# A change to a kernel

A Trainium2 kernel in raw Bass. Each change is traced through the code before it is run; then its result is given, and at the end why.

## The inputs

From the reference program:

~~~python
kernel_name = 'mk_flamingo_gated_d1_seqx_r8_f5e131'
~~~

The reference program's inputs, by name, type and shape:

~~~text
x: float32 [32, 100, 256]
ctx_2048: float32 [32, 1444, 256]
mask_BxS2_ik0: int32 [32, 1444]
g_xattn: float32 [1]
g_ffn: float32 [1]
L0_xattn_Wq: float32 [256, 256]
L0_xattn_bq: float32 [256]
L0_xattn_Wk: float32 [256, 256]
L0_xattn_bk: float32 [256]
L0_xattn_Wv: float32 [256, 256]
L0_xattn_bv: float32 [256]
L0_xattn_Wo: float32 [256, 256]
L0_xattn_bo: float32 [256]
L0_xattn_ln_gamma: float32 [256]
L0_xattn_ln_beta: float32 [256]
L0_xattn_residual_scale: float32 []
L0_ffn_router_w: float32 [8, 256]
L0_ffn_gate_w: float32 [8, 176, 256]
L0_ffn_up_w: float32 [8, 176, 256]
L0_ffn_down_w: float32 [8, 256, 176]
~~~

## The kernel

This version passes the check below. Parts that the changes do not touch are left out, as marked.

~~~python
from contextlib import ExitStack
import numpy as np
import concourse.bass as bass
from concourse import mybir
F32 = mybir.dt.float32
F32R = mybir.dt.float32r
I32 = mybir.dt.int32
ALU = mybir.AluOpType
ACT = mybir.ActivationFunctionType
AX_X = mybir.AxisListType.X
P = 128
B, S, T, D = 32, 100, 1444, 256
H, HD = 16, 16
E, I = 8, 176
EPS_LN = 1e-5
EPS_PROBS = 1e-8
SCORE_CLIP = 50.0
RES_SCALE_MAX = 0.3
EXP_HI = float(np.exp(np.float64(SCORE_CLIP)))
EXP_LO = float(np.exp(np.float64(-SCORE_CLIP)))
KC = D // P
TOK = B * S
NT = TOK // P
BT = 5
NBLK = NT // BT
CPB = 4
CHUNK = T // CPB
CW = CHUNK + 1
KEYS = [121, 120, 120]
KOFF = [0, 121, 241]
NKT = len(KEYS)
G, HG = 4, 4
GR = HG * HD
UPC = 2 * NKT
UPB = UPC * CPB
NCH = B * CPB
# ... lines 37 to 43 stand in the diff
NDN = NF * D // PIECE
NPIECE = NGU + NDN
LOADS = 4
DEPTH = 9
DELTA_ROOT, X1_ROOT = 4, 6
FIRST_PIECE = 3
def build(nc, x, ctx_t, mask_t, g_xattn, g_ffn, wq, bq, wk, bk, wv, bv, wo, bo, gamma, beta, rs, router,
          w_ffn, out):
    top = ExitStack()
    def sem(name):
        return top.enter_context(nc.semaphore(name))
    def sb(stack, name, shape, dt=F32):
        return stack.enter_context(nc.sbuf_tensor(name, shape, dt))
    with top:
        ps = top.enter_context(nc.psum_tensor("ps", [P, 8, 512], F32))
        psf = ps[:].rearrange("p b n -> p (b n)")
        x_all = sb(top, "x_all", [P, NT, D])
        qc = sb(top, "qc", [P, G, TOK])
        ident = sb(top, "ident", [P, P])
        wo_sb = sb(top, "wo_sb", [P, KC, D])
        gam = sb(top, "gam", [P, D])
        bet = sb(top, "bet", [P, D])
        bo_sb = sb(top, "bo_sb", [P, D])
        bv_sb = sb(top, "bv_sb", [P, D])
        bq_sb = sb(top, "bq_sb", [P, G])
        bk_sb = sb(top, "bk_sb", [P, KC])
        rw_sb = sb(top, "rw_sb", [P, KC, E])
# ... lines 71 to 93 stand in the diff
        m_bias = sb(attn, "m_bias", [P, NKT, NCH])
        w_raw = sb(attn, "w_raw", [P, KC, D])
        w_raw2 = sb(attn, "w_raw2", [P, KC, D])
        w_raw3 = sb(attn, "w_raw3", [P, KC, D])
        wk_p = sb(attn, "wk_p", [P, 2, KC, D], F32R)
# ... lines 99 to 116 stand in the diff
        xts = sb(ffn, "xts", [P, 2, KC, P])
        w_p = sb(ffn, "w_p", [P, 2, NPIECE, PIECE], F32R)
        outp = ExitStack()
        w_in = sb(outp, "w_in", [P, NPIECE, PIECE])
        stg = sb(outp, "stg", [P, 2, G, P])
        ctxn = sb(outp, "ctxn", [P, 2, D])
        ctxt = sb(outp, "ctxt", [P, 2, KC, P])
        dlt = sb(outp, "dlt", [P, 2, D])
        zed = sb(outp, "zed", [P, 2, D])
# ... lines 126 to 132 left out
        actt_p = sb(ffn, "actt_p", [P, 2, NF, P], F32R)
        act = sb(ffn, "act", [P, 2, NF * P])
        xs_p = sb(ffn, "xs_p", [P, 2, 2, KC, P], F32R)
        sil = sb(ffn, "sil", [P, 3, I])
        y_out = sb(ffn, "y_out", [P, 2, D])
        r_a = sb(ffn, "r_a", [P, NT, E])
        r_b = sb(ffn, "r_b", [P, NT, E])
# ... lines 140 to 145 stand in the diff
        hst_lo = sem("hst_lo")
        wq_split = sem("wq_split")
        q_projected = sem("q_projected")
        q_stored = sem("q_stored")
        w_split = sem("w_split")
        mask_ready = sem("mask_ready")
        pads_set = sem("pads_set")
# ... lines 153 to 160 left out
        pool_chain = sem("pool_chain")
# ... lines 162 to 209 left out
        def tps(kc, lo, n):
            return psf[:, kc * 1024 + lo:kc * 1024 + lo + n]
        def qps(g, half):
            return ps[:, 4 + 2 * (g % 2) + half, 0:BT * P // 2]
        def kps(m):
            return ps[:, m, 0:CW]
        vps = ps[:, 2, 0:D]
        ctx_ps = ps[:, 3, 0:G * S]
        def sps(u):
            return ps[:, 4 + 2 * (u % 2):6 + 2 * (u % 2), 0:HG * S]
# ... lines 220 to 224 left out
        block = top.enter_context(nc.Block())
        def gu_w(p, kc, e):
            return w_p[:, p, 0:NGU].rearrange("p n w -> p (n w)")[:, (kc * E + e) * 2 * I:(kc * E + e + 1) * 2 * I]
        def dn_w(p, f):
            return w_p[:, p, NGU:NPIECE].rearrange("p n w -> p (n w)")[:, f * D:(f + 1) * D]
        def tile_steps(eng, step):
            start = DEPTH + 2
            stop = start + (NT - start) // 2 * 2
# ... lines 233 to 237 left out
            for t in range(stop, NT + DEPTH):
                step(t, t % 2)
        def exists(i):
            return not isinstance(i, int) or 0 <= i < NT
# ... lines 242 to 246 left out
            return one(w_p[:, part], k)
        def piece_of_step(t, slot):
            if slot != FIRST_PIECE % 2:
                return None
            if not isinstance(t, int):
                return ((t - FIRST_PIECE) // 2)
            k = (t - FIRST_PIECE) // 2
# ... lines 254 to 276 stand in the diff
                load_chunk(0, c)
            with sp.Fori(1, B) as b:
                for c in range(CPB):
                    sp.wait_ge(at_split, b * 2 * CPB + 2 * (c - 1))
                    load_chunk(b, c)
            sp.wait_ge(ctx_saved, B)
            for k in range(LOADS):
                n = NPIECE // LOADS
                sp.dma_start(w_in[:, k * n:(k + 1) * n], w_ffn[:, k * n:(k + 1) * n]).then_inc(w_loaded[k], 16)
            def store(i, slot):
                sp.wait_ge(y_ready, i + 1)
                dst = out[i * P:(i + 1) * P, :] if isinstance(i, int) else out[bass.ds(i * P, P), :]
                sp.dma_start(dst, y_out[:, slot, :]).then_inc(y_stored[slot], 16)
            with sp.Fori(0, NT // 2) as r:
                store(r * 2, 0)
                store(r * 2 + 1, 1)
            store(NT - 1, 0)
            sp.wait_ge(y_stored[0], 16 * (NT // 2 + 1))
            sp.wait_ge(y_stored[1], 16 * (NT // 2))
        @block.gpsimd
        def _(pool):
            nc.gpsimd.memset(ident[:], 1.0).then_inc(pool_chain, 1)
            nc.gpsimd.memset(head_mask[:], 1.0).then_inc(pool_chain, 1)
            pool.wait_ge(pool_chain, 2)
            nc.gpsimd.affine_select(out=ident[:], in_=ident[:], compare_op=ALU.is_equal, fill=0.0, base=0,
                                    pattern=[[-1, P]], channel_multiplier=1).then_inc(consts_made, 1)
            for half in range(2):
                w = head_mask[half * GR:(half + 1) * GR]
                nc.gpsimd.affine_select(out=w, in_=w, compare_op=ALU.is_ge, fill=0.0, base=0,
                                        pattern=[[-HD, HG], [0, S]], channel_multiplier=1).then_inc(pool_chain, 1)
                pool.wait_ge(pool_chain, 3 + 2 * half)
# ... lines 308 to 313 stand in the diff
                    k = b * (2 * G) + BASE + 2 * g
                    q = qc[:, g, b * S:(b + 1) * S] if isinstance(b, int) else qc[:, g, bass.ds(b * S, S)]
                    hi = qbd[:, slot, 0, g] if isinstance(b, int) else \
                        qbd[:, bass.ds(slot, 1), 0, g].rearrange("p o h s -> p (o h) s")
                    lo = qbd[:, slot, 1, g] if isinstance(b, int) else \
                        qbd[:, bass.ds(slot, 1), 1, g].rearrange("p o h s -> p (o h) s")
                    prod = qprod[:, g % 2]
                    nc.gpsimd.tensor_tensor(prod, q.unsqueeze(1).to_broadcast([P, HG, S]), head_mask[:],
                                            ALU.mult).then_inc(pool_chain, 1)
                    pool.wait_ge(pool_chain, k + 1)
# ... lines 324 to 336 stand in the diff
                lo = 0 if exists(t - DELTA_ROOT) else 1
                hi = 2 if exists(t - X1_ROOT) else 1
                if lo >= hi:
                    return
                if lo == 0:
                    pool.wait_ge(delta_var, t - DELTA_ROOT + 1)
                    used(pool, x1_ready, t - DELTA_ROOT - 1)
                if hi == 2:
                    pool.wait_ge(x1_var, t - X1_ROOT + 1)
                    used(pool, xn_ready, t - X1_ROOT - 1)
                nc.gpsimd.tensor_tensor(var_eps[:, slot, lo:hi], mv[:, slot, lo:hi, 1],
                                        eps_ln[:].to_broadcast([P, hi - lo]), ALU.add).then_inc(vars_widened, 1)
                pool.wait_ge(vars_widened, t - DELTA_ROOT + 1)
                nc.gpsimd.tensor_tensor(rstds[:, slot, lo:hi], var_eps[:, slot, lo:hi],
                                        minus_half[:].to_broadcast([P, hi - lo]), ALU.pow).then_inc(roots_ready, 1)
            def split_low(k):
                pool.wait_ge(w_hi, k + 1)
                nc.gpsimd.tensor_tensor(piece(1, k), one(w_in, k), piece(0, k).bitcast(F32),
                                        ALU.subtract).then_inc(w_lo, 1)
            def step(t, slot):
                roots(t, slot)
# ... lines 358 to 360 left out
            pool.wait_ge(ctx_saved, B)
            tile_steps(pool, step)
        @block.vector
        def _(dve):
            n_chain = [0]
            def linked(ins):
# ... lines 367 to 430 stand in the diff
                if not (isinstance(g, int) and g < 2):
                    dve.wait_ge(v_projected, NKT * (g - 1))
                dve.tensor_copy(at_p[:, s, 0, :, 0:CHUNK], at_raw[:, s]).then_inc(at_split, 1)
            def split_lo(g, c):
                s = c % 2
                dve.wait_ge(at_split, g * 2 + 1)
                dve.tensor_tensor(at_p[:, s, 1, :, 0:CHUNK], at_raw[:, s], at_p[:, s, 0, :, 0:CHUNK].bitcast(F32),
                                  ALU.subtract).then_inc(at_split, 1)
            def key_lo(g, c, m):
                for h in range(2):
                    grp = 2 * m + h
                    dve.wait_ge(k_hi, g * G + grp + 1)
                    dve.scalar_tensor_tensor(out=kt_p[GR:P, c % 2, grp, :], in0=kps(m)[h * GR:(h + 1) * GR],
                                             scalar=bk_sb[h * GR:(h + 1) * GR, m:m + 1],
                                             in1=kt_p[0:GR, c % 2, grp, :].bitcast(F32),
                                             op0=ALU.add, op1=ALU.subtract).then_inc(k_lo, 1)
            def value_tile(g, c, t):
                dve.wait_ge(v_projected, g * NKT + t + 1)
                if not (isinstance(g, int) and g < 2):
                    dve.wait_ge(pv_done, (g - 2) * UPC + 2 * t + 2)
                n = KEYS[t]
                dve.tensor_tensor(v_sb[0:n, c % 2, t, :, 0:HD], vps[0:n].rearrange("p (h d) -> p h d", h=H),
                                  bv_sb[0:n].rearrange("p (h d) -> p h d", h=H), ALU.add).then_inc(v_ready, 1)
            def clip(U, u):
                dve.wait_ge(exped, U + 1)
                n = KEYS[(u % UPC) // 2]
                e = ex[0:n, u % NE]
                dve.tensor_scalar(e, e, EXP_LO, EXP_HI, ALU.max, ALU.min).then_inc(clipped, 1)
            def attend(b, last_batch):
                for u in range(UPB):
# ... lines 461 to 466 left out
                    if v == 3 and more:
                        value_tile(g + 1, c + 1, 1)
                    if v < 2 and more:
                        key_lo(g + 1, c + 1, v)
                    if not (last_batch and c >= CPB - 2):
                        if v == 2:
# ... lines 473 to 481 stand in the diff
                value_tile(0, 0, t)
            attend(0, False)
            with dve.Fori(1, B - 1) as b:
                attend(b, False)
            attend(B - 1, True)
            def eps_times_sum(i, slot):
                dve.wait_ge(stage_transposed, i + 1)
                dve.tensor_scalar(den[:, 0, slot], sums(slot), EPS_PROBS, None, ALU.mult).then_inc(eps_sums, 1)
            def sums(slot):
                return ps[:, slot].rearrange("p (h c) -> p h c", c=32)[:, :, HD]
            def denominator(i, slot):
                dve.wait_ge(eps_sums, i + 1)
                dve.tensor_tensor(den[:, 1, slot], sums(slot), den[:, 0, slot], ALU.add).then_inc(den_ready, 1)
            def factor(i, slot):
                dve.wait_ge(den_ready, i + 1)
                dve.reciprocal(den[:, 2, slot], den[:, 1, slot]).then_inc(recip_ready, 1)
            def norm_ctx(i, slot):
                dve.wait_ge(recip_ready, i + 1)
                used(dve, ctxn_transposed, i - 1)
                dve.tensor_tensor(ctxn[:, slot].rearrange("p (h d) -> p h d", h=H),
                                  ps[:, slot].rearrange("p (h c) -> p h c", c=32)[:, :, 0:HD],
                                  den[:, 2, slot].unsqueeze(2).to_broadcast([P, H, HD]), ALU.mult
                                  ).then_inc(ctx_normed, 1)
            def stats_of_delta(i, slot):
                dve.wait_ge(delta_ready, i + 1)
                dve.bn_stats(st_d[:, slot], dlt[:, slot]).then_inc(delta_stats, 1)
            def var_of_delta(i, slot):
# ... lines 509 to 512 left out
                dve.bn_aggr(mv[:, slot, 0], st_d[:, slot]).then_inc(delta_var, 1)
            def centre_delta(i, slot):
                dve.wait_ge(delta_var, i + 1)
                dve.scalar_tensor_tensor(out=zed[:, slot], in0=dlt[:, slot], scalar=mv[:, slot, 0, 0:1], in1=gam[:],
                                         op0=ALU.subtract, op1=ALU.mult).then_inc(zed_ready, 1)
            def first_residual(i, slot):
                dve.wait_ge(zed_ready, i + 1)
                dve.wait_ge(roots_ready, i + 1)
                dve.wait_ge(beta_added, NT)
                dve.scalar_tensor_tensor(out=one(x_all, i), in0=zed[:, slot], scalar=rstds[:, slot, 0:1],
                                         in1=one(x_all, i), op0=ALU.mult, op1=ALU.add).then_inc(x1_ready, 1)
            def stats_of_x1(i, slot):
                dve.wait_ge(x1_ready, i + 1)
                dve.nop(nofuse=True)
                dve.bn_stats(st_x[:, slot], one(x_all, i)).then_inc(x1_stats, 1)
            def var_of_x1(i, slot):
# ... lines 529 to 532 left out
                dve.bn_aggr(mv[:, slot, 1], st_x[:, slot]).then_inc(x1_var, 1)
            def norm_x1(i, slot):
                dve.wait_ge(roots_ready, i + X1_ROOT - DELTA_ROOT + 1)
                used(dve, xn_transposed, i - 1)
                dve.tensor_scalar(xn[:, slot], one(x_all, i), mv[:, slot, 1, 0:1], rstds[:, slot, 1:2],
                                  ALU.subtract, ALU.mult).then_inc(xn_ready, 1)
            def keep_logits(i, slot):
                dve.wait_ge(logits_done, i + 1)
                dve.tensor_copy(one(lg, i), ps[:, 6 + slot, D:D + E]).then_inc(logits_kept, 1)
# ... lines 542 to 549 left out
            dve.wait_ge(logits_kept, NT)
            dve.wait_ge(w_lo, NPIECE)
            def input_lo(i, slot):
                dve.wait_ge(xs_hi, i + 1)
                dve.tensor_tensor(xs_p[:, slot, 1], tile_cols(qc[:, 2:4], i), xs_p[:, slot, 0].bitcast(F32),
                                  ALU.subtract).then_inc(xs_lo, 1)
            input_lo(0, 0)
            for e in range(E):
                dve.memset(iota_e[:, :, e:e + 1], float(e))
            m1, m2, first_e, wgt = (r_m[:, q] for q in range(4))
            def wide(m):
                return m.unsqueeze(2).to_broadcast([P, NT, E])
            linked(dve.tensor_reduce(m1, lg[:], AX_X, ALU.max))
            linked(dve.tensor_tensor(r_a[:], lg[:], wide(m1), ALU.not_equal))
            linked(dve.scalar_tensor_tensor(out=r_b[:], in0=r_a[:], scalar=float(E), in1=iota_e[:], op0=ALU.mult,
                                            op1=ALU.add))
            linked(dve.tensor_reduce(first_e, r_b[:], AX_X, ALU.min))
            linked(dve.tensor_tensor(r_a[:], iota_e[:], wide(first_e), ALU.is_equal))
            linked(dve.scalar_tensor_tensor(out=r_b[:], in0=r_a[:], scalar=-3.0e38, in1=lg[:], op0=ALU.mult,
                                            op1=ALU.add))
            linked(dve.tensor_reduce(m2, r_b[:], AX_X, ALU.max))
            linked(dve.tensor_tensor(first_e, m2, m1, ALU.subtract))
            dve.tensor_copy(m2, first_e).then_inc(gap_ready, 1)
            dve.wait_ge(gap_exped, 1)
            linked(dve.tensor_scalar(wgt, wgt, 1.0, None, ALU.add))
            linked(dve.reciprocal(wgt, wgt))
            dve.tensor_tensor(lg[:], r_a[:], wide(wgt), ALU.mult).then_inc(combine_ready, 1)
            dve.wait_ge(combine_ready, 1)
            def hidden(i, slot, e):
# ... lines 579 to 581 left out
                dve.scalar_tensor_tensor(out=act[:, slot, e * I:(e + 1) * I], in0=sil[:, e % 2], scalar=col,
                                         in1=gu_ps(e)[:, I:2 * I], op0=ALU.mult, op1=ALU.mult).then_inc(act_ready, 1)
            def hidden_lo(i, q):
                n = min(4, NF - 4 * q)
                dve.wait_ge(actt_hi, i * 3 + q + 1)
                dve.tensor_tensor(actt_p[:, 1, 4 * q:4 * q + n].rearrange("p f n -> p (f n)"), ps[:, 2 + q, 0:n * P],
                                  actt_p[:, 0, 4 * q:4 * q + n].rearrange("p f n -> p (f n)").bitcast(F32),
                                  ALU.subtract).then_inc(actt_lo, 1)
            def finish(i, slot):
# ... lines 591 to 596 left out
                dve.scalar_tensor_tensor(out=y_out[:, slot], in0=ps[:, 5, 0:D], scalar=tg[:, 1:2], in1=one(x_all, i),
                                         op0=ALU.mult, op1=ALU.add).then_inc(y_ready, 1)
# ... lines 599 to 609 left out
            expert_tile(1, 1, True, True)
            with dve.Fori(1, NT // 2) as r:
                expert_tile(r * 2, 0, True, True)
                expert_tile(r * 2 + 1, 1, True, True)
            expert_tile(NT - 1, 0, True, False)
            for q in range(3):
                hidden_lo(NT - 1, q)
# ... lines 617 to 640 stand in the diff
                ac.wait_ge(k_projected, g * 2 + m + 1)
                if not (isinstance(g, int) and g < 2):
                    ac.wait_ge(scored, g * UPC - UPC)
                for h in range(2):
                    ac.activation(kt_p[0:GR, c % 2, 2 * m + h, :], kps(m)[h * GR:(h + 1) * GR], ACT.Identity,
                                  bias=bk_sb[h * GR:(h + 1) * GR, m:m + 1]).then_inc(k_hi, 1)
            def column(tab, n, t, g):
                return tab[0:n, t, g:g + 1] if isinstance(g, int) else tab[0:n, t, bass.ds(g, 1)]
            def expo(b, u, g):
                n, t = KEYS[(u % UPC) // 2], (u % UPC) // 2
# ... lines 651 to 655 left out
                ac.activation(ex[0:n, u % NE], sps(u)[0:n], ACT.Exp, bias=column(m_bias, n, t, g),
                              scale=column(m_scale, n, t, g)).then_inc(exped, 1)
            def save_ctx(b):
                ac.wait_ge(pv_done, b * UPB + UPB)
                ac.wait_ge(q_built, b * G + G)
                dst = qc[:, :, b * S:(b + 1) * S] if isinstance(b, int) else qc[:, :, bass.ds(b * S, S)]
                ac.copy(dst, ctx_ps.rearrange("p (g s) -> p g s", g=G)).then_inc(ctx_saved, 1)
# ... lines 663 to 678 left out
            def stage(i, slot):
# ... lines 680 to 682 left out
                ac.copy(stg[:, slot], tile_cols(qc, i)).then_inc(staged, 1)
            def transposed_ctx(i, slot):
                ac.wait_ge(ctxn_transposed, i + 1)
                used(ac, o_projected, i - 1)
                ac.copy(ctxt[:, slot].rearrange("p k n -> p (k n)"), ps[:, 2 + slot, 0:D]).then_inc(ctxt_ready, 1)
            def scaled_delta(i, slot):
                ac.wait_ge(o_projected, i + 1)
                used(ac, zed_ready, i - 1)
                ac.activation(dlt[:, slot], ps[:, 4 + slot, 0:D], ACT.Copy, scale=rsc[:, 0:1]
                              ).then_inc(delta_ready, 1)
            def transposed_xn(i, slot):
                ac.wait_ge(xn_transposed, i + 1)
                used(ac, logits_done, i - 1)
                src = ps[:, 6 + slot, 0:D].rearrange("p (k n) -> p k n", k=KC)
                ac.copy(xts[:, slot], src).then_inc(xts_ready, 1)
                ac.copy(tile_cols(qc[:, 2:4], i), src).then_inc(xt_kept, 1)
            def split_high(k):
                if isinstance(k, int):
                    ac.wait_ge(w_loaded[k * LOADS // NPIECE], 16)
                ac.copy(piece(0, k), one(w_in, k)).then_inc(w_hi, 1)
# ... lines 703 to 719 left out
            ac.wait_ge(xt_kept, NT)
            def input_hi(i, slot):
                if not (isinstance(i, int) and i < 2):
                    ac.wait_ge(gu_done, i * E - E)
                src = qc[:, 2:4, i * P:(i + 1) * P] if isinstance(i, int) else qc[:, 2:4, bass.ds(i * P, P)]
                ac.copy(xs_p[:, slot, 0], src).then_inc(xs_hi, 1)
# ... lines 726 to 730 left out
            def hidden_hi(i, q):
# ... lines 732 to 735 left out
                ac.copy(actt_p[:, 0, 4 * q:4 * q + n].rearrange("p f n -> p (f n)"), ps[:, 2 + q, 0:n * P]
# ... lines 737 to 749 left out
            with ac.Fori(1, NT // 2) as r:
                expert_tile(r * 2, 0, True, True)
                expert_tile(r * 2 + 1, 1, True, True)
            expert_tile(NT - 1, 0, True, False)
            for q in range(3):
                hidden_hi(NT - 1, q)
        @block.tensor
        def _(pe):
            def parts(dst, lhs, rhs, rounds):
                last = None
                todo = [(k, a, b) for k in range(rounds) for a, b in ((0, 0), (0, 1), (1, 0))]
                for q, (k, a, b) in enumerate(todo):
# ... lines 762 to 777 stand in the diff
                        pe.wait_ge(q_stored, n - 1)
                    for half in range(2):
# ... lines 780 to 790 stand in the diff
                if not (isinstance(g, int) and g < 1):
                    pe.wait_ge(k_lo, g * G - G + 2 * m + 2)
                s = c % 2
                parts(kps(m), lambda p, kc: wk_p[:, p, kc, m * P:(m + 1) * P], lambda p, kc: at_p[:, s, p, kc, :],
                      KC).then_inc(k_projected, 1)
            def project_values(g, c, t):
                if not (isinstance(g, int) and g * NKT + t < 1):
                    pe.wait_ge(v_ready, g * NKT + t)
                s, o, n = c % 2, KOFF[t], KEYS[t]
                parts(vps[0:n], lambda p, kc: at_p[:, s, p, kc, o:o + n], lambda p, kc: wv_p[:, p, kc, :],
                      KC).then_inc(v_projected, 1)
            def scores(b, u, g):
                v = u % UPC
                t, half = v // 2, v % 2
                o, n = KOFF[t], KEYS[t]
# ... lines 806 to 808 left out
                if t == 0:
                    pe.wait_ge(k_lo, g * G + 2 * half + 2)
                if u == 0:
                    pe.wait_ge(q_built, b * G + G)
                last = None
                for h in range(2):
                    grp = 2 * half + h
                    for part in range(2):
                        q = qbd[:, b % 2, part, grp] if isinstance(b, int) else \
                            qbd[:, bass.ds(b % 2, 1), part, grp].rearrange("p o h s -> p (o h) s")
                        last = pe.matmul(sps(u)[0:n, h], kt_p[:, (u // UPC) % 2, grp, o:o + n],
                                         q, start=part == 0, stop=part == 1)
                last.then_inc(scored, 1)
            def weigh_values(b, u):
                v = u % UPC
                c, t, half = u // UPC, v // 2, v % 2
                n = KEYS[t]
                U = b * UPB + u
                pe.wait_ge(clipped, U + 1)
                if half == 0:
                    pe.wait_ge(v_ready, (b * CPB + c) * NKT + t + 1)
                if u == 0 and not (isinstance(b, int) and b == 0):
                    pe.wait_ge(ctx_saved, b)
                last = None
                for q in range(2 * HG):
                    h = 2 * HG * half + q
                    s, j = h // HG, h % HG
                    last = pe.matmul(ctx_ps[32 * j:32 * j + VW, s * S:(s + 1) * S], v_sb[0:n, c % 2, t, h, :],
                                     ex[0:n, u % NE, q // HG, j * S:(j + 1) * S],
                                     start=u == 0 and s == 0, stop=u >= UPB - 2 and s == 2 * half + 1,
                                     skip_group_check=True)
                last.then_inc(pv_done, 1)
# ... lines 841 to 852 left out
                            if w >= 0:
                                weigh_values(b, w)
                            elif not first_batch:
                                weigh_values(b - 1, w + UPB)
                    if v == 3 and more:
                        project_values(g + 1, c + 1, 1)
            project_keys(0, 0, 0)
# ... lines 860 to 865 stand in the diff
            attend(B - 1, False, True)
            for u in range(UPB - LAG + 1, UPB):
                weigh_values(B - 1, u)
            pe.wait_ge(params_loaded, 16 * NPARAM)
            def transpose_stage(i, slot):
                pe.wait_ge(staged, i + 1)
                used(pe, ctx_normed, i - 1)
                for g in range(G):
                    last = pe.transpose(ps[:, slot, g * P:(g + 1) * P], stg[:, slot, g], ident[:])
                last.then_inc(stage_transposed, 1)
            def transpose_ctx(i, slot):
                pe.wait_ge(ctx_normed, i + 1)
                used(pe, ctxt_ready, i - 1)
                for kc in range(KC):
                    last = pe.transpose(ps[:, 2 + slot, kc * P:(kc + 1) * P], ctxn[:, slot, kc * P:(kc + 1) * P],
                                        ident[:])
                last.then_inc(ctxn_transposed, 1)
            def project_ctx(i, slot):
                pe.wait_ge(ctxt_ready, i + 1)
                used(pe, delta_ready, i - 1)
                dst = ps[:, 4 + slot, 0:D]
                for kc in range(KC):
                    pe.matmul(dst, ctxt[:, slot, kc], wo_sb[:, kc], start=kc == 0, stop=False)
                pe.matmul(dst, ident[:], bo_sb[:], start=False, stop=True).then_inc(o_projected, 1)
            def transpose_xn(i, slot):
                pe.wait_ge(xn_ready, i + 1)
                used(pe, logits_kept, i - 1)
                for kc in range(KC):
                    last = pe.transpose(ps[:, 6 + slot, kc * P:(kc + 1) * P], xn[:, slot, kc * P:(kc + 1) * P],
                                        ident[:])
                last.then_inc(xn_transposed, 1)
            def logits(i, slot):
                pe.wait_ge(xts_ready, i + 1)
                pe.wait_ge(xt_kept, i + 1)
                for kc in range(KC):
                    last = pe.matmul(ps[:, 6 + slot, D:D + E], xts[:, slot, kc], rw_sb[:, kc], start=kc == 0,
                                     stop=kc == KC - 1)
                last.then_inc(logits_done, 1)
# ... lines 904 to 909 left out
            pe.wait_ge(xt_kept, NT)
            pe.wait_ge(logits_kept, NT)
            pe.wait_ge(w_lo, NPIECE)
            def gate_up(i, slot, e):
                if not (isinstance(i, int) and i == 0 and e < 4):
                    pe.wait_ge(act_ready, i * E + e - 3)
                parts(gu_ps(e)[:, 0:2 * I], lambda p, kc: xs_p[:, slot, p, kc, :],
                      lambda p, kc: gu_w(p, kc, e), KC).then_inc(gu_done, 1)
            def transpose_hidden(i, slot, q):
# ... lines 919 to 923 left out
                for f in range(4 * q, 4 * q + n):
                    last = pe.transpose(ps[:, 2 + q, (f % 4) * P:(f % 4 + 1) * P], act[:, slot, f * P:(f + 1) * P],
                                        ident[:])
                last.then_inc(act_transposed, 1)
            def down_proj(i):
# ... lines 929 to 931 left out
                parts(ps[:, 5, 0:D], lambda p, f: actt_p[:, p, f, :], dn_w,
# ... lines 933 to 943 left out
            with pe.Fori(1, NT // 2) as r:
                expert_tile(r * 2, 0, True)
                expert_tile(r * 2 + 1, 1, True)
            expert_tile(NT - 1, 0, True)
            for q in range(3):
                transpose_hidden(NT - 1, 0, q)
            down_proj(NT - 1)
def kernel(x, ctx_2048, mask_BxS2_ik0, g_xattn, g_ffn, L0_xattn_Wq, L0_xattn_bq, L0_xattn_Wk, L0_xattn_bk,
# ... lines 952 to 955 left out
    def lay(a):
        return np.ascontiguousarray(a)
    def weight(w):
        w = np.asarray(w)
        return lay(w.T.reshape(KC, P, w.shape[0]).transpose(1, 0, 2))
    def experts_in(w):
        return np.asarray(w).transpose(2, 0, 1).reshape(KC, P, E, I).transpose(1, 0, 2, 3)
    gate_up = np.concatenate([experts_in(L0_ffn_gate_w), experts_in(L0_ffn_up_w)], axis=3)
    down = np.asarray(L0_ffn_down_w).transpose(0, 2, 1).reshape(NF, P, D).transpose(1, 0, 2)
    bq = np.asarray(L0_xattn_bq).reshape(G, GR)
    data = {
        "x": lay(np.asarray(x).reshape(TOK, D)),
        "ctx_t": lay(np.asarray(ctx_2048).reshape(NCH, CHUNK, KC, P).transpose(0, 3, 2, 1)),
        "mask_t": lay(np.asarray(mask_BxS2_ik0).reshape(NCH, CHUNK).T),
        "g_xattn": lay(np.asarray(g_xattn).reshape(1)),
        "g_ffn": lay(np.asarray(g_ffn).reshape(1)),
        "wq": weight(L0_xattn_Wq),
        "bq": lay(np.concatenate([bq, bq], axis=1).T),
        "wk": weight(L0_xattn_Wk),
        "bk": lay(np.asarray(L0_xattn_bk).reshape(KC, P).T),
        "wv": weight(L0_xattn_Wv),
        "bv": lay(L0_xattn_bv),
        "wo": weight(L0_xattn_Wo),
        "bo": lay(L0_xattn_bo),
        "gamma": lay(L0_xattn_ln_gamma),
        "beta": lay(L0_xattn_ln_beta),
        "rs": lay(np.asarray(L0_xattn_residual_scale).reshape(1)),
        "router": weight(L0_ffn_router_w),
        "w_ffn": lay(np.concatenate([gate_up.reshape(P, -1), down.reshape(P, -1)], axis=1).reshape(P, NPIECE, PIECE)),
# ... lines 985 to 988 left out
    out = nc.dram_tensor("out", (TOK, D), F32, kind="ExternalOutput").ap()
    build(nc, *args, out)
    r = run_bass_kernel_spmd(nc, [data], core_ids=[0])
    return r.results[0]["out"].reshape(B, S, D)
~~~

## The check

Each version is built for the chip and then run in the instruction-level simulator with its race detector on. The run must end, and the outputs must be finite and agree with the reference within bounds. A version can fail by a data race, a semaphore race, a deadlock, NaN or inf, wrong values, a read of memory that it has not written, or a refusal by the build. The simulator fills memory that was never written with NaN and refuses most reads of bytes that still belong to an earlier tile. The race detector takes semaphore waits and drains, with what follows from them, as order. Queue order serves between TensorE's matmuls and transposes, except in the row-tile case below; on another engine it does not order a compute instruction's write after an earlier compute instruction's read, whatever the distance. It also counts as data races, when nothing orders them, two engines on one PSUM bank and 32-partition quadrant, reads included; two matmuls from different row tiles of one tiling mode into one bank and quadrant; and two Pool instructions in which different Q7 cores both read or both write the same 16 partitions, the cores being counted from each operand's start partition. A wait on an engine's compute instruction covers its earlier compute instructions. Most reads of SBUF or PSUM bytes last written under another tensor's name are refused, padding included.

## Change 1, to the kernel above

~~~diff
--- before.py
+++ after.py
@@ -37,7 +37,7 @@
 NE = 4
 LAG = 3
 VW = HD + 1
-NPARAM = 11 + 3 + NKT
+NPARAM = 10 + 3 + NKT
 NF = E * I // P
 PIECE = 4 * I
 NGU = KC * E * 2 * I // PIECE
@@ -71,23 +71,17 @@
         scal = sb(top, "scal", [P, 3])
         tg = sb(top, "tg", [P, 2])
         rsc = sb(top, "rsc", [P, 1])
-        stats = sb(top, "stats", [P, NT, 6])
-        mean = sb(top, "mean", [P, NT])
-        var = sb(top, "var", [P, NT])
-        tmp_s = sb(top, "tmp_s", [P, 2, NT])
-        rstd = sb(top, "rstd", [P, NT])
         eps_ln = sb(top, "eps_ln", [P, 1])
         minus_half = sb(top, "minus_half", [P, 1])
         lg = sb(top, "lg", [P, NT, E])
         params_loaded = sem("params_loaded")
+        wq_loaded = sem("wq_loaded")
         x_loaded = [sem(f"x_loaded{k}") for k in range(NBLK)]
         consts_made = sem("consts_made")
         chain = sem("chain")
-        std_ready = sem("std_ready")
         gates_ready = sem("gates_ready")
         gates_applied = sem("gates_applied")
         rsc_ready = sem("rsc_ready")
-        var_ready = sem("var_ready")
         attn = ExitStack()
         mask_i = sb(attn, "mask_i", [P, NKT, NCH], I32)
         m_scale = sb(attn, "m_scale", [P, NKT, NCH])
@@ -99,18 +93,22 @@
         wv_p = sb(attn, "wv_p", [P, 2, KC, D], F32R)
         head_mask = sb(attn, "head_mask", [P, HG, S])
         zeros = sb(attn, "zeros", [P, 512])
+        at_raw = sb(attn, "at_raw", [P, 2, KC, CHUNK])
+        at_p = sb(attn, "at_p", [P, 2, 2, KC, CW], F32R)
+        qbd = sb(attn, "qbd", [P, 2, 2, G, HG, S], F32R)
+        qprod = sb(attn, "qprod", [P, 2, HG, S])
         first = ExitStack()
         wq_p = sb(first, "wq_p", [P, 2, KC, G, 2, GR], F32R)
-        hs = sb(first, "hs", [P, BT, D])
-        hst_p = sb(first, "hst_p", [P, 2, KC, BT * P], F32R)
+        hs = sb(first, "hs", [P, 2, BT, D])
+        hst_p = sb(first, "hst_p", [P, 2, 2, KC, BT * P], F32R)
+        stats = sb(first, "stats", [P, NT, 6])
+        mv_in = sb(first, "mv_in", [P, NT, 2])
+        var_in = sb(first, "var_in", [P, NT])
+        rstd = sb(first, "rstd", [P, NT])
         first.close()
-        at_raw = sb(attn, "at_raw", [P, 2, KC, CHUNK])
-        at_p = sb(attn, "at_p", [P, 2, 2, KC, CW], F32R)
         kt_p = sb(attn, "kt_p", [P, 2, G, CW], F32R)
         v_sb = sb(attn, "v_sb", [P, 2, NKT, H, VW])
         ex = sb(attn, "ex", [P, NE, 2, HG * S])
-        qbd = sb(attn, "qbd", [P, 2, 2, G, HG, S], F32R)
-        qprod = sb(attn, "qprod", [P, 2, HG, S])
         attn.close()
         ffn = ExitStack()
         xn = sb(ffn, "xn", [P, 2, D])
@@ -140,6 +138,11 @@
         iota_e = sb(ffn, "iota_e", [P, NT, E])
         r_m = sb(ffn, "r_m", [P, 4, NT])
         ffn.close()
+        x_stats = sem("x_stats")
+        x_var = sem("x_var")
+        x_var_eps = sem("x_var_eps")
+        x_rstd = sem("x_rstd")
+        eps_set = sem("eps_set")
         hs_ready = sem("hs_ready")
         hs_transposed = sem("hs_transposed")
         hst_hi = sem("hst_hi")
@@ -254,23 +257,23 @@
             return k if 0 <= k < NPIECE else None
         @block.sync
         def _(sp):
-            for k in range(NBLK):
+            def load_x(k):
                 sp.dma_start(x_all[:, k * BT:(k + 1) * BT, :],
                              x.rearrange("(n p) d -> p n d", p=P)[:, k * BT:(k + 1) * BT, :]).then_inc(x_loaded[k], 16)
-            plain = [(w_raw, wq), (w_raw2, wk), (w_raw3, wv), (wo_sb, wo), (bq_sb, bq), (bk_sb, bk), (rw_sb, router)]
-            for dst, src in plain:
+            load_x(0)
+            load_x(1)
+            sp.dma_start(w_raw[:], wq).then_inc(wq_loaded, 16)
+            load_x(2)
+            for dst, src in ((w_raw2, wk), (w_raw3, wv)):
                 sp.dma_start(dst[:], src).then_inc(params_loaded, 16)
-            for dst, src in ((bv_sb, bv), (bo_sb, bo), (gam, gamma), (bet, beta)):
-                sp.dma_start(dst[:], src.partition_broadcast(P)).then_inc(params_loaded, 16)
-            for k, src in enumerate((g_xattn, g_ffn, rs)):
-                sp.dma_start(scal[:, k:k + 1], src.partition_broadcast(P)).then_inc(params_loaded, 16)
+            load_x(3)
+            load_x(4)
             for t in range(NKT):
                 sp.dma_start(mask_i[0:KEYS[t], t, :], mask_t[KOFF[t]:KOFF[t] + KEYS[t], :]).then_inc(params_loaded, 16)
             def load_chunk(b, c):
                 sp.dma_start(at_raw[:, c % 2], ctx_t[b * CPB + c] if isinstance(b, int)
                              else ctx_t[bass.ds(b * CPB + c, 1)].rearrange("o p k n -> (o p) k n")
                              ).then_inc(at_loaded[c % 2], 16)
-            sp.wait_ge(q_stored, G * NBLK)
             for c in range(CPB):
                 if c >= 2:
                     sp.wait_ge(at_split, 2 * (c - 1))
@@ -308,6 +311,15 @@
                 nc.gpsimd.affine_select(out=w, in_=w, compare_op=ALU.is_ge, fill=0.0, base=HD - 1,
                                         pattern=[[HD, HG], [0, S]], channel_multiplier=-1).then_inc(pool_chain, 1)
             pool.wait_ge(pool_chain, 6)
+            pool.wait_ge(eps_set, 2)
+            for k in range(NBLK):
+                tiles = slice(k * BT, (k + 1) * BT)
+                pool.wait_ge(x_var, (k + 1) * BT)
+                nc.gpsimd.tensor_tensor(var_in[:, tiles], mv_in[:, tiles, 1], eps_ln[:].to_broadcast([P, BT]), ALU.add
+                                        ).then_inc(x_var_eps, 1)
+                pool.wait_ge(x_var_eps, k + 1)
+                nc.gpsimd.tensor_tensor(rstd[:, tiles], var_in[:, tiles], minus_half[:].to_broadcast([P, BT]), ALU.pow
+                                        ).then_inc(x_rstd, 1)
             BASE = 6
             def build_q(b, slot):
                 for g in range(G):
@@ -324,13 +336,15 @@
                     nc.gpsimd.tensor_copy(hi, prod).then_inc(pool_chain, 1)
                     pool.wait_ge(pool_chain, k + 2)
                     nc.gpsimd.tensor_tensor(lo, prod, hi.bitcast(F32), ALU.subtract).then_inc(q_built, 1)
-            pool.wait_ge(q_stored, G * NBLK)
+            pool.wait_ge(q_stored, G)
             build_q(0, 0)
             build_q(1, 1)
             pool.wait_ge(gates_applied, 2)
+            pool.wait_ge(hs_ready, NT)
             with pool.Fori(0, NT) as i:
                 nc.gpsimd.tensor_tensor(one(x_all, i), one(x_all, i), bet[:], ALU.add).then_inc(beta_added, 1)
             with pool.Fori(2, B) as b:
+                pool.wait_ge(q_stored, G * NBLK)
                 pool.wait_ge(scored, b * UPB - UPB)
                 build_q(b, b % 2)
             def roots(t, slot):
@@ -367,64 +381,58 @@
                 n_chain[0] += 1
                 ins.then_inc(chain, 1)
                 dve.wait_ge(chain, n_chain[0])
-            def mean_and_var():
-                linked(dve.tensor_tensor(mean[:], stats[:, :, 1], stats[:, :, 4], ALU.add))
-                linked(dve.tensor_scalar(mean[:], mean[:], 0.5, None, ALU.mult))
-                linked(dve.tensor_tensor(tmp_s[:, 0], stats[:, :, 1], stats[:, :, 4], ALU.subtract))
-                linked(dve.scalar_tensor_tensor(out=tmp_s[:, 1], in0=tmp_s[:, 0], scalar=0.25, in1=tmp_s[:, 0],
-                                                op0=ALU.mult, op1=ALU.mult))
-                linked(dve.tensor_tensor(tmp_s[:, 0], stats[:, :, 2], stats[:, :, 5], ALU.add))
-                dve.scalar_tensor_tensor(out=var[:], in0=tmp_s[:, 0], scalar=1.0 / D, in1=tmp_s[:, 1],
-                                         op0=ALU.mult, op1=ALU.add).then_inc(var_ready, 1)
-            dve.memset(minus_half[:], -0.5).then_inc(pads_set, 1)
-            dve.memset(eps_ln[:], EPS_LN).then_inc(var_ready, 1)
+            dve.memset(minus_half[:], -0.5).then_inc(eps_set, 1)
+            dve.memset(eps_ln[:], EPS_LN).then_inc(eps_set, 1)
             dve.memset(zeros[:], 0.0).then_inc(pads_set, 1)
-            for k in range(NBLK):
+            dve.memset(at_p[:, :, :, :, CHUNK:CW].bitcast(F32), 0.0).then_inc(pads_set, 1)
+            def x_moments(k):
                 dve.wait_ge(x_loaded[k], 16)
+                for n in range(k * BT, (k + 1) * BT):
+                    dve.bn_stats(stats[:, n, :], x_all[:, n, :]).then_inc(x_stats, 1)
+                for n in range(k * BT, (k + 1) * BT):
+                    dve.wait_ge(x_stats, n + 1)
+                    dve.bn_aggr(mv_in[:, n, :], stats[:, n, :]).then_inc(x_var, 1)
+            def norm_x(k):
+                dve.wait_ge(x_rstd, k + 1)
+                if k >= 2:
+                    dve.wait_ge(hs_transposed, k - 1)
                 for j in range(BT):
                     n = k * BT + j
-                    last = dve.bn_stats(stats[:, n, :], x_all[:, n, :])
-            linked(last)
-            mean_and_var()
-            dve.wait_ge(params_loaded, 16 * NPARAM)
-            raw_g = w_raw[:].rearrange("p k (g c) -> p k g c", g=G)
-            for twin in range(2):
-                dve.tensor_copy(wq_p[:, 0, :, :, twin, :], raw_g).then_inc(wq_split, 1)
-            dve.wait_ge(wq_split, 2)
-            for twin in range(2):
-                for kc in range(KC):
-                    dve.tensor_tensor(wq_p[:, 1, kc, :, twin, :], raw_g[:, kc], wq_p[:, 0, kc, :, twin, :].bitcast(F32),
-                                      ALU.subtract).then_inc(wq_split, 1)
-            dve.tensor_copy(wk_p[:, 0], w_raw2[:]).then_inc(w_split, 1)
-            dve.tensor_copy(wv_p[:, 0], w_raw3[:]).then_inc(w_split, 1)
-            dve.wait_ge(w_split, 2)
-            dve.tensor_tensor(wk_p[:, 1], w_raw2[:], wk_p[:, 0].bitcast(F32), ALU.subtract).then_inc(w_split, 1)
-            dve.tensor_tensor(wv_p[:, 1], w_raw3[:], wv_p[:, 0].bitcast(F32), ALU.subtract).then_inc(w_split, 1)
-            inv = 1.0 / float(np.sqrt(HD))
-            for t in range(NKT):
-                linked(dve.tensor_scalar(m_scale[0:KEYS[t], t], mask_i[0:KEYS[t], t], 0.5, inv, ALU.is_gt, ALU.mult))
-                dve.tensor_scalar(m_bias[0:KEYS[t], t], m_scale[0:KEYS[t], t], SCORE_CLIP / inv, -SCORE_CLIP,
-                                  ALU.mult, ALU.add).then_inc(mask_ready, 1)
-            dve.wait_ge(gates_ready, 2)
-            dve.tensor_scalar(rsc[:], scal[:, 2:3], 0.0, RES_SCALE_MAX, ALU.max, ALU.min).then_inc(rsc_ready, 1)
-            for v in (gam, bet):
-                dve.tensor_scalar(v[:], v[:], tg[:, 0:1], None, ALU.mult).then_inc(gates_applied, 1)
-            dve.wait_ge(std_ready, 1)
-            linked(dve.reciprocal(rstd[:], rstd[:]))
-            for k in range(NBLK):
-                for j in range(BT):
-                    n = k * BT + j
-                    if k >= 1:
-                        dve.wait_ge(hs_transposed, k)
-                    dve.tensor_scalar(hs[:, j, :], x_all[:, n, :], mean[:, n:n + 1], rstd[:, n:n + 1],
+                    dve.tensor_scalar(hs[:, k % 2, j, :], x_all[:, n, :], mv_in[:, n, 0:1], rstd[:, n:n + 1],
                                       ALU.subtract, ALU.mult).then_inc(hs_ready, 1)
+            def normed_lo(k):
                 for kc in range(KC):
                     dve.wait_ge(hst_hi, KC * k + kc + 1)
-                    dve.tensor_tensor(hst_p[:, 1, kc], tps(kc, 0, BT * P), hst_p[:, 0, kc].bitcast(F32),
+                    dve.tensor_tensor(hst_p[:, k % 2, 1, kc], tps(kc, 0, BT * P), hst_p[:, k % 2, 0, kc].bitcast(F32),
                                       ALU.subtract).then_inc(hst_lo, 1)
-            dve.wait_ge(q_stored, G * NBLK)
-            dve.memset(v_sb[:, :, :, :, HD:VW], 1.0).then_inc(pads_set, 1)
-            dve.memset(at_p[:, :, :, :, CHUNK:CW].bitcast(F32), 0.0).then_inc(pads_set, 1)
+            def split_query_weights():
+                dve.wait_ge(wq_loaded, 16)
+                raw_g = w_raw[:].rearrange("p k (g c) -> p k g c", g=G)
+                for twin in range(2):
+                    dve.tensor_copy(wq_p[:, 0, :, :, twin, :], raw_g).then_inc(wq_split, 1)
+                dve.wait_ge(wq_split, 2)
+                for twin in range(2):
+                    for kc in range(KC):
+                        dve.tensor_tensor(wq_p[:, 1, kc, :, twin, :], raw_g[:, kc],
+                                          wq_p[:, 0, kc, :, twin, :].bitcast(F32), ALU.subtract).then_inc(wq_split, 1)
+            def split_key_value_weights():
+                dve.tensor_copy(wk_p[:, 0], w_raw2[:]).then_inc(w_split, 1)
+                dve.tensor_copy(wv_p[:, 0], w_raw3[:]).then_inc(w_split, 1)
+                dve.wait_ge(w_split, 2)
+                dve.tensor_tensor(wk_p[:, 1], w_raw2[:], wk_p[:, 0].bitcast(F32), ALU.subtract).then_inc(w_split, 1)
+                dve.tensor_tensor(wv_p[:, 1], w_raw3[:], wv_p[:, 0].bitcast(F32), ALU.subtract).then_inc(w_split, 1)
+            def make_masks():
+                inv = 1.0 / float(np.sqrt(HD))
+                for t in range(NKT):
+                    linked(dve.tensor_scalar(m_scale[0:KEYS[t], t], mask_i[0:KEYS[t], t], 0.5, inv, ALU.is_gt,
+                                             ALU.mult))
+                    dve.tensor_scalar(m_bias[0:KEYS[t], t], m_scale[0:KEYS[t], t], SCORE_CLIP / inv, -SCORE_CLIP,
+                                      ALU.mult, ALU.add).then_inc(mask_ready, 1)
+            def apply_gates():
+                dve.wait_ge(gates_ready, 2)
+                dve.tensor_scalar(rsc[:], scal[:, 2:3], 0.0, RES_SCALE_MAX, ALU.max, ALU.min).then_inc(rsc_ready, 1)
+                for v in (gam, bet):
+                    dve.tensor_scalar(v[:], v[:], tg[:, 0:1], None, ALU.mult).then_inc(gates_applied, 1)
             def split_hi(g, c):
                 s = c % 2
                 dve.wait_ge(at_loaded[s], (g - s) * 8 + 16)
@@ -473,9 +481,31 @@
                             split_hi(g + 2, c)
                         if v == 4:
                             split_lo(g + 2, c)
+            x_moments(0)
+            x_moments(1)
+            norm_x(0)
+            split_query_weights()
+            x_moments(2)
+            normed_lo(0)
+            norm_x(1)
+            dve.wait_ge(params_loaded, 16 * NPARAM)
+            split_key_value_weights()
+            x_moments(3)
+            norm_x(2)
+            normed_lo(1)
+            make_masks()
+            apply_gates()
+            x_moments(4)
+            norm_x(3)
+            normed_lo(2)
+            norm_x(4)
+            normed_lo(3)
             for g in range(2):
                 split_hi(g, g)
                 split_lo(g, g)
+            normed_lo(4)
+            dve.wait_ge(q_stored, G * NBLK)
+            dve.memset(v_sb[:, :, :, :, HD:VW], 1.0).then_inc(pads_set, 1)
             key_lo(0, 0, 0)
             key_lo(0, 0, 1)
             for t in range(NKT):
@@ -617,24 +647,32 @@
             finish(NT - 1, 0)
         @block.scalar
         def _(ac):
-            def roots(k):
-                ac.wait_ge(var_ready, k + 2)
-                ac.activation(rstd[:], var[:], ACT.Sqrt, bias=eps_ln[:, 0:1]).then_inc(std_ready, 1)
-            ac.wait_ge(params_loaded, 16 * NPARAM)
-            for k in range(2):
-                ac.activation(tg[:, k:k + 1], scal[:, k:k + 1], ACT.Tanh).then_inc(gates_ready, 1)
-            roots(0)
-            for k in range(NBLK):
+            for dst, src in ((bq_sb, bq), (bk_sb, bk), (rw_sb, router), (wo_sb, wo)):
+                ac.dma_start(dst[:], src).then_inc(params_loaded, 16)
+            for dst, src in ((bv_sb, bv), (bo_sb, bo), (gam, gamma), (bet, beta)):
+                ac.dma_start(dst[:], src.partition_broadcast(P)).then_inc(params_loaded, 16)
+            for k, src in enumerate((g_xattn, g_ffn, rs)):
+                ac.dma_start(scal[:, k:k + 1], src.partition_broadcast(P)).then_inc(params_loaded, 16)
+            def normed_hi(k):
                 for kc in range(KC):
                     ac.wait_ge(hs_transposed, k + 1)
-                    if k >= 1:
-                        ac.wait_ge(q_projected, G * k)
-                    ac.copy(hst_p[:, 0, kc], tps(kc, 0, BT * P)).then_inc(hst_hi, 1)
+                    if k >= 2:
+                        ac.wait_ge(q_projected, G * (k - 1))
+                    ac.copy(hst_p[:, k % 2, 0, kc], tps(kc, 0, BT * P)).then_inc(hst_hi, 1)
+            def store_queries(k):
                 for g in range(G):
                     ac.wait_ge(q_projected, G * k + g + 1)
                     ac.activation(qc[:, g, k * BT * P:(k + 1) * BT * P].rearrange("p (h n) -> p h n", h=2),
                                   ps[:, 4 + 2 * (g % 2):6 + 2 * (g % 2), 0:BT * P // 2], ACT.Identity,
                                   bias=bq_sb[:, g:g + 1]).then_inc(q_stored, 1)
+            normed_hi(0)
+            ac.wait_ge(params_loaded, 16 * NPARAM)
+            for k in range(2):
+                ac.activation(tg[:, k:k + 1], scal[:, k:k + 1], ACT.Tanh).then_inc(gates_ready, 1)
+            for k in range(NBLK):
+                if k + 1 < NBLK:
+                    normed_hi(k + 1)
+                store_queries(k)
             ac.wait_ge(mask_ready, NKT)
             ac.wait_ge(q_stored, G * NBLK)
             def key_hi(g, c, m):
@@ -762,16 +800,16 @@
                     last = pe.matmul(dst, lhs(a, k), rhs(b, k), start=q == 0, stop=q == len(todo) - 1)
                 return last
             pe.wait_ge(consts_made, 1)
-            for k in range(NBLK):
+            def transpose_normed(k):
                 if k >= 1:
                     pe.wait_ge(hst_lo, KC * k)
                 for j in range(BT):
                     pe.wait_ge(hs_ready, BT * k + j + 1)
                     for kc in range(KC):
-                        last = pe.transpose(tps(kc, j * P, P), hs[:, j, kc * P:(kc + 1) * P], ident[:])
+                        last = pe.transpose(tps(kc, j * P, P), hs[:, k % 2, j, kc * P:(kc + 1) * P], ident[:])
                 last.then_inc(hs_transposed, 1)
+            def project_queries(k):
                 pe.wait_ge(hst_lo, KC * (k + 1))
-                pe.wait_ge(wq_split, 2 + 2 * KC)
                 for g in range(G):
                     n = G * k + g
                     if n >= 2:
@@ -780,11 +818,16 @@
                         w = BT * P // 2
                         last = parts(qps(g, half),
                                      lambda p, kc: wq_p[:, p, kc, g].rearrange("p t c -> p (t c)"),
-                                     lambda p, kc: hst_p[:, p, kc, half * w:(half + 1) * w], KC)
+                                     lambda p, kc: hst_p[:, k % 2, p, kc, half * w:(half + 1) * w], KC)
                     last.then_inc(q_projected, 1)
+            transpose_normed(0)
+            pe.wait_ge(wq_split, 2 + 2 * KC)
+            for k in range(NBLK):
+                if k + 1 < NBLK:
+                    transpose_normed(k + 1)
+                project_queries(k)
             pe.wait_ge(w_split, 4)
-            pe.wait_ge(pads_set, 4)
-            pe.wait_ge(q_stored, G * NBLK)
+            pe.wait_ge(pads_set, 2)
             pe.matmul(ps[:, 3, :], zeros[:, 0:P], zeros[:], start=True, stop=True).then_inc(ctx_cleared, 1)
             def project_keys(g, c, m):
                 pe.wait_ge(at_split, g * 2 + 2)
@@ -860,6 +903,8 @@
             project_keys(0, 0, 1)
             for t in range(NKT):
                 project_values(0, 0, t)
+            pe.wait_ge(pads_set, 3)
+            pe.wait_ge(q_stored, G * NBLK)
             attend(0, True, False)
             with pe.Fori(1, B - 1) as b:
                 attend(b, False, False)
~~~

### Trace

1. The diff, hunk by hunk.
- `NPARAM` becomes 10 + 3 + 3 = 16.
- `stats`, `mean`, `var`, `tmp_s`, `rstd`, `std_ready`, `var_ready` leave `top`; `wq_loaded` is new.
- `at_raw`, `at_p`, `qbd`, `qprod` move ahead of `first`; `hs` and `hst_p` get two slots; `stats`, `mv_in`, `var_in`, `rstd` join `first`. `kt_p`, `v_sb`, `ex` reuse the bytes of `first`.
- New semaphores `x_stats`, `x_var`, `x_var_eps`, `x_rstd`, `eps_set`.
- Sync: loads reordered, eleven DMAs move to ScalarE, the `q_stored` wait before `load_chunk` goes.
- Pool: new `rstd` loop; `q_stored` wait lowered to G; waits on `hs_ready` and `q_stored` added.
- VectorE: helpers, interleaved by block; `pads_set` recounted.
- ScalarE: DMAs, `normed_hi(k + 1)` ahead of `store_queries(k)`.
- TensorE: `transpose_normed(k + 1)` ahead of `project_queries(k)`; the `ctx_cleared` matmul and `project_keys` lose the `q_stored` wait, which now stands before `attend`.

2. `params_loaded`: Sync gives 2 + 3 DMAs, ScalarE 4 + 4 + 3; total 16 = `NPARAM`. Every printed wait is for the full 256. `wq_loaded` has one DMA and one wait at 16. The counts agree.

3. Space per partition, with PIECE = 704, in bytes. `top`: `x_all` 25600, `qc` 51200, `ident` 512, `wo_sb` 2048, four vectors 4096, `lg` 800, small ones about 130: about 84400. `attn` before `first`: masks 3 × 1536 = 4608, `w_raw*` 6144, `wk_p` and `wv_p` 8192, `head_mask` 1600, `zeros` 2048, `at_raw` 5776, `at_p` 11584, `qbd` 25600, `qprod` 3200: 68752. `first`: `wq_p` 8192, `hs` 10240, `hst_p` 20480, statistics 1000: 39912. That makes about 193100 bytes; the peak comes in `ffn` and `outp`, with `top` about 202700 bytes. The Trainium skill, "SBUF — State Buffer", gives about 208 KiB usable. It fits with about 10,000 bytes left.

4. Does Pool's `build_q(0, 0)` collide with the new loop? `BASE = 6` counts `pool_chain` only, and the new instructions increment `x_var_eps` and `x_rstd`. `eps_set` at 2 covers both memsets. `x_var` at 5(k+1) covers the `bn_aggr` of block k; `x_var_eps` at k+1 orders the add before the pow. All operands start at partition 0, so each Q7 core stays on its own partitions. `q_stored` at 4 covers columns 0 to 639 of `qc`; batches 0 and 1 read 0 to 199. `hs_ready` at 25 orders the beta add after the last `norm_x` read of `x_all`. Batches 2 onward wait for `q_stored` at 20.

5. Can the interleaved order deadlock? VectorE: `norm_x(0)`, `normed_lo(0)` needs `hst_hi` 2, from `normed_hi(0)`, which needs `hs_transposed` 1. `norm_x(2)` needs `hs_transposed` 1. `normed_lo(1)` needs `normed_hi(1)`, which needs T1, which needs `hst_lo` 2 and `hs_ready` 10; both come earlier on VectorE. `norm_x(3)` needs T1. `normed_hi(2)` needs T2 and `q_projected` 4; TensorE runs T0, T1, Q0, T2, and groups 2 and 3 of Q0 need `q_stored` 1 and 2 from `store_queries(0)`, which stands before `normed_hi(2)`. `norm_x(4)` needs `x_rstd` 5, made before Pool blocks on `q_stored`, and T2. `normed_lo(3)` needs T3, which needs `hst_lo` 6 and `hs_ready` 20, both earlier. T4 needs `hst_lo` 8 and `hs_ready` 25. No cycle forms.

6. Slots and banks of the first phase. `norm_x(k)` rewrites slot k % 2 after `hs_transposed` k−1, the end of T(k−2). `normed_hi(k)` rewrites `hst_p` slot k % 2 after `q_projected` 4(k−1), the end of Q(k−2); `normed_lo(k)` follows through `hst_hi`. `tps(0, ...)` lies in banks 0 and 1, `tps(1, ...)` at columns 1024 to 1663 in banks 2 and 3. T(k) waits `hst_lo` 2k, so both readers are done. ScalarE reads banks 2 and 3 while VectorE reads 0 and 1; VectorE reaches 2 and 3 after `hst_hi` 2k+2. The `ctx_cleared` matmul into bank 3 and `kps` in banks 0 and 1 follow Q4's wait on `hst_lo` 10. These close.

7. `pads_set`: `zeros` 1, `at_p` pad 2, `v_sb` ones 3. TensorE waits 2 before the clearing matmul and `project_keys`, and 3 before `attend`, which does not block `value_tile(0, 0, t)` since the memset precedes it. Other waits on `pads_set` would stand in lines left out.

8. `at_raw` and `at_p` no longer share bytes with `first`, so the early `load_chunk` and the pad memset need no `q_stored`. `at_p` is padded under its own name before `project_keys` reads CW columns.

9. Aliases of `first`. `kt_p` takes 11584 bytes from the start: all of `wq_p` and the first 3392 bytes of `hs`. ScalarE writes it after `q_stored` 20, which follows Q4 and T4; VectorE waits the same value before `v_sb` and `key_lo`. `v_sb` (6528 bytes) ends at 18112, inside `hs`; `ex` (12800) ends at 30912, inside `hst_p`. The statistics start at 38912 and are not overlaid in `attn`. `ex` is written on ScalarE after the same wait. The reuse is ordered.

10. Removed wait on TensorE: `project_keys(0, 0, m)` and `project_values(0, 0, t)` now run without `q_stored` 20. They write banks 0, 1, 2, while `store_queries(4)` reads banks 4 to 7. `project_values` waits `v_ready`, made after VectorE's `q_stored` wait. `scores` in banks 4 to 7 follows the new wait before `attend`. No bank is shared.

11. Removed waits on VectorE and order on one engine. `make_masks` and `split_key_value_weights` follow `params_loaded`; `apply_gates` waits `gates_ready` 2, given right after `normed_hi(0)`. `bn_aggr` waits `x_stats` n+1 for the same-engine read. `norm_x` reads `mv_in` after `x_rstd`, which follows `x_var`. `chain` is counted by `n_chain` at build. `split_hi(0, 0)` and `(1, 1)` wait `at_loaded` 16 and increment `at_split` only. `store_queries` reads `bq_sb` after ScalarE's own `params_loaded` wait. Later Pool reads of `eps_ln` and `minus_half` follow `eps_set`.

12. Could a wait be met by the wrong increments? `q_stored`, `hst_hi`, `x_var` each have one producing engine. `at_loaded[0]` gets its second DMA only after `at_split` 2. `x_loaded[k]` has one DMA each. None is ambiguous.

13. Values and operands. `bn_aggr` gives mean and variance in `mv_in[:, n, 0:2]`, matching the later use of `mv`; `rstd` = (var + eps)^−0.5 replaces the reciprocal of the square root. Pool operands are SBUF fp32, `[P, 5]`, with `mv_in` stepped by 2. ScalarE DMAs are plain copies without cast, which the Trainium skill, "DMA: Bandwidth & Descriptors", allows from that queue. `hst_p[:, k % 2, ...]` in the lambdas binds the argument `k` of the call.

14. Weighing. No printed line leaves an access unordered, a count wrong or a cycle open. The riskiest new access is ScalarE's rewrite of `hst_p[:, k % 2, 0, kc]` while TensorE projects the other slot; `ac.wait_ge(q_projected, G * (k - 1))` closes it. The remaining risk lies in omitted waits on `pads_set`. The version is expected to pass.

Verdict before the run: it passes the check (chance of passing: 80 in 100).

### Result

The version passed the check.

## Why change 1 passed

A near version failed with a data race:

~~~text
RaceCondition: Serialization hazard (Pool instruction with Q7 core 0 reading SBUF partitions 64-79 then Pool instruction with Q7 core 4 reading SBUF partitions 64-79): the earlier instruction is Pool instruction #12 and engine Pool is only synchronized with Pool instructions through #11 when the current instruction issues; two Q7 cores both reading, or both writing, the same 16 SBUF partitions at the same time can corrupt data and hang the Pool engine (seen on trn2 hardware). Make the Pool engine wait for the earlier instruction's completion before it issues the current one.
Earlier instruction:
[cut]
~~~

From that version to this one:

~~~diff
--- before.py
+++ after.py
@@ -311,4 +311,5 @@
                 nc.gpsimd.affine_select(out=w, in_=w, compare_op=ALU.is_ge, fill=0.0, base=HD - 1,
                                         pattern=[[HD, HG], [0, S]], channel_multiplier=-1).then_inc(pool_chain, 1)
+            pool.wait_ge(pool_chain, 6)
             pool.wait_ge(eps_set, 2)
             for k in range(NBLK):
@@ -320,5 +321,4 @@
                 nc.gpsimd.tensor_tensor(rstd[:, tiles], var_in[:, tiles], minus_half[:].to_broadcast([P, BT]), ALU.pow
                                         ).then_inc(x_rstd, 1)
-            pool.wait_ge(pool_chain, 6)
             BASE = 6
             def build_q(b, slot):
~~~

The place most open to failure is Pool's new `rstd` loop, which follows the `affine_select` calls on `head_mask`. With GR = 64, the call for `half = 1` works on `head_mask[64:128]`. The cores are counted from the operand's start partition, so Q7 core 0 reads partitions 64-79. The new `tensor_tensor(var_in[:, tiles], mv_in[:, tiles, 1], ...)` starts at partition 0, so core 4 reads partitions 64-79.

The rule comes from the message: two Q7 cores both reading, or both writing, the same 16 partitions at once can corrupt data and hang Pool.

`pool.wait_ge(pool_chain, 6)` keeps them apart. `pool_chain` counts 2 memsets and 4 `head_mask` selects, so 6 is the completion of the last select, and the wait stands before the loop.

The near version has that wait after the loop. Its last `pool_chain` wait before the loop is 3 + 2·1 = 5, which covers the first select of half 1 but not the second; `eps_set` and `x_var` are incremented by VectorE and say nothing of Pool. This fits the message: synchronized through #11, hazard with #12. The message is cut before it names the pair. In the printed code the only Pool instruction starting at partition 64 that the wait at 5 leaves uncovered is the last `affine_select`, and the Pool compute instruction after it is the first add into `var_in`.

On a chip. No chip run of this version is shown, and a pass in the simulator leaves that open.

The trace in hindsight. The pass was forecast without closing the hazard that the near version shows. Step 4 examined the new loop against `build_q` and wrote "All operands start at partition 0, so each Q7 core stays on its own partitions". That holds for the loop, but the Pool instruction before it, the `affine_select` on `head_mask[64:128]`, starts at partition 64. `pool.wait_ge(pool_chain, 6)` is named in no step. Step 14 named `hst_p` as the riskiest access; its wait holds. Step 10 says that `project_values` waits `v_ready`, which is false for `project_values(0, 0, 0)`: it skips that wait, and its write to bank 2 is safe because it follows Q4's wait on `hst_lo` 10 and `store_queries(4)` reads other banks. Steps 7 and 14 rested on left-out `pads_set` waits; the pass settles that doubt for the simulator.

To carry over. When a change adds Pool instructions after one whose operand starts at another partition, and different Q7 cores of the two both read, or both write, the same 16 partitions, check that a wait or an explicit drain that covers the earlier instruction stands before the first such new one, even where the two touch different tensors.
